# A change to a kernel

A Trainium2 kernel in raw Bass. Each change is traced through the code before it is run; then its result is given, and at the end why.

## The inputs

From the reference program:

~~~python
kernel_name = 'mk_conv_attn_hybrid_d2_conv_nhwc512_r4_e9dcb6'
~~~

The reference program's inputs, by name, type and shape:

~~~text
x: float32 [8, 48, 48, 128]
L0_conv_W_in: float32 [128, 512]
L0_conv_conv_k: float32 [3, 3, 1, 256]
L0_conv_W_xproj: float32 [256, 40]
L0_conv_W_dt: float32 [8, 256]
L0_conv_b_dt: float32 [256]
L0_conv_A_log: float32 [16]
L0_conv_Dskip: float32 [256]
L0_conv_W_dtN: float32 [256, 16]
L0_conv_b_dtN: float32 [16]
L0_conv_ln_g: float32 [256]
L0_conv_ln_b: float32 [256]
L0_conv_W_out: float32 [256, 128]
L0_conv_b_out: float32 [128]
L1_attn_norm_gamma: float32 [128]
L1_attn_w_qkv: float32 [384, 128]
L1_attn_w_out: float32 [128, 128]
L1_attn_out_gamma: float32 [128]
L1_ffn_Wg: float32 [128, 8]
L1_ffn_W1: float32 [8, 128, 384]
L1_ffn_W2: float32 [8, 384, 128]
L1_ffn_W3: float32 [8, 128, 384]
L1_ffn_b3: float32 [8, 384]
~~~

## The kernel

This version passes the check below. Parts that the changes do not touch are left out, as marked.

~~~python
from contextlib import ExitStack
import numpy as np
import concourse.bass as bass
from concourse import mybir
ALU = mybir.AluOpType
ACT = mybir.ActivationFunctionType
AX = mybir.AxisListType
# ... lines 8 to 13 stand in the diff
DI, NS, RK = 256, 16, 8
HV = DI // P
T = 384
ROWS = T // W
NC = L // T
TT = T // P
NT = L // P
JB = P // NS
NB = DI // JB
QD = 4
NH, DH = 8, 16
# ... lines 25 to 37 stand in the diff
    idx = np.arange(P)
    group = (idx[:, None] // 4 == idx[None, :] // 4).astype(np.float32) / 4
    heads = (idx[:, None] // DH == idx[None, :] // DH).astype(np.float32)
    mean = np.full((P, P), 1.0 / DI, np.float32)
# ... lines 42 to 50 stand in the diff
    with ExitStack() as ctx:
        def sb(name, shape, dt=F32):
            return ctx.enter_context(nc.sbuf_tensor(name, shape, dt))
# ... lines 54 to 60 stand in the diff
        w_z = sb("w_z", [P, DI])
        w_xp = sb("w_xp", [P, HV, RK + 2 * NS])
# ... lines 63 to 65 left out
        w_out = sb("w_out", [P, HV, D])
        b_out, ones = sb("b_out", [1, D]), sb("ones", [1, P])
        vecs = sb("vecs", [P, 16])
        w_qkv = sb("w_qkv", [P, 3 * D])
# ... lines 70 to 77 stand in the diff
        gx = sb("gx", [P, H + 2, W + 2])
        t1 = sb("t1", [P, NT, D])
        big_t = sb("big_t", [P, L])
        big_k = sb("big_k", [P, L])
        big_u = sb("big_u", [P, NT, D])
        qv = sb("qv", [P, 2, NT, D])
# ... lines 84 to 107 left out
        st = sb("st", [P, NT, 6])
        mv = sb("mv", [P, NT, 2])
        r1, r2, nb = (sb(n, [P, NT]) for n in ("r1", "r2", "nb"))
# ... lines 111 to 117 stand in the diff
        ps_dt, ps_x, ps_y, ps_conv = (psum(n) for n in ("ps_dt", "ps_x", "ps_y", "ps_conv"))
        ps_main, ps_h, ps_g, ps_sum = (psum(n) for n in ("ps_main", "ps_h", "ps_g", "ps_sum"))
        class Next:
            def __init__(self, j):
                self.j = j
        class Sem:
            def __init__(self, name, per, unit=1, first=0):
                self.sem = ctx.enter_context(nc.semaphore(name))
                self.per, self.unit, self.first = per, unit, first
            def at(self, i, k):
                if isinstance(i, Next):
                    return i.j * (self.per * self.unit) + (self.first + (self.per + k) * self.unit)
                return i * (self.per * self.unit) + (self.first + k * self.unit)
        banks = [ps_main, ps_h, ps_g, ps_sum]
        MAIN, HB, GB, SB = range(4)
# ... lines 133 to 135 left out
            scan_uses += [f"{name}{c + dc}" for name, n, dc in BESIDE if 0 <= c + dc < NC]
# ... lines 137 to 149 stand in the diff
            aux_of[name] = (b, aux_per[b])
            aux_per[b] += 1
        bank_names = ("main", "h", "g", "sum")
        aux_full = [Sem(f"{bank_names[b]}_full", aux_per[b]) for b in range(4)]
        aux_free = [Sem(f"{bank_names[b]}_free", aux_per[b], first=1) for b in range(4)]
        def aux(name):
            return banks[aux_of[name][0]]
        def free(i, name):
            b, k = aux_of[name]
            return aux_free[b].sem, aux_free[b].at(i, k)
        def full(i, name):
            b, k = aux_of[name]
            return aux_full[b].sem, aux_full[b].at(i, k + 1)
        def read(i, name):
            b, k = aux_of[name]
            return aux_free[b].sem, aux_free[b].at(i, k + 1)
        def fills(name):
            return aux_full[aux_of[name][0]].sem
        def frees(name):
            return aux_free[aux_of[name][0]].sem
# ... lines 170 to 176 left out
        SC = NB * NC
        s_const = Sem("s_const", 0)
        s_half = Sem("s_half", 0)
        s_clear, s_setup, s_rate = Sem("s_clear", 0), Sem("s_setup", 0), Sem("s_rate", 0)
# ... lines 181 to 189 left out
        s_dtread = Sem("s_dtread", SC, first=1)
        s_xrep = Sem("s_xrep", SC)
        s_xread = Sem("s_xread", SC, first=1)
# ... lines 193 to 202 left out
        s_xc = Sem("s_xc", 2 * NC, first=1)
        s_gn = Sem("s_gn", 2)
# ... lines 205 to 212 stand in the diff
        s_qexp = Sem("s_qexp", 1)
        s_q = Sem("s_q", 1)
        s_top, s_topexp = Sem("s_top", 1), Sem("s_topexp", 1)
        act_step, act_post = Sem("act_step", ACT_STEPS[0]), Sem("act_post", ACT_STEPS[1])
# ... lines 217 to 244 stand in the diff
                (state[:, 0:6, :].rearrange("p s t -> p (s t)"), a["conv_k"].broadcast_to([P, 9 * DI])),
                (w_xp[:, :, :], a["w_xp"].rearrange("(h p) n -> p h n", p=P)),
                (w_dtn[:, :, :], a["w_dtn"].rearrange("(h p) n -> p h n", p=P)),
                (w_dt[:, :], a["w_dt"]),
# ... lines 249 to 255 stand in the diff
            n_const = 16 * len(loads)
            def stack(i, c, k):
                s_full, dst_of = ((s_xstack, x_stack), (s_dtstack, dt_stack))[k]
                sp.wait_ge(s_lo.sem, s_lo.at(i, 2 * c + k + 1))
                for part in range(PARTS):
# ... lines 261 to 285 stand in the diff
            image(None, B - 1)
        @block.gpsimd
        def _(pool):
# ... lines 289 to 296 stand in the diff
                        k = NB * c + n
                        pool.wait_ge(s_state.sem, s_state.at(i, k + 1))
# ... lines 299 to 307 stand in the diff
            pe.wait_ge(s_clear.sem, N_CLEAR)
            pe.wait_ge(s_setup.sem, N_SETUP)
            def transposes(i, names, src):
                for g, name in enumerate(names):
                    pe.wait_ge(*free(i, name))
                    for k in range(TT):
                        ins = pe.transpose(aux(name)[:, P * k:P * k + P], src(TT * g + k), eye[:, :])
                    ins.then_inc(fills(name), 1)
# ... lines 316 to 318 left out
            def group_norm(i):
                for k, name in enumerate(("gm", "gv")):
                    pe.wait_ge(*free(i, name))
                    pe.wait_ge(s_gn.sem, s_gn.at(i, k + 1))
                    pe.matmul(aux(name)[:, 0:1], group[:, :], gmv[:, 2 * k:2 * k + 1], start=True, stop=True).then_inc(fills(name), 1)
            def halves(i, name, lhs, rhs, rows=P, inputs=()):
                pe.wait_ge(*free(i, name))
                for x in other_bank(name, *inputs):
                    pe.wait_ge(*read(i, x))
                for hf in range(HV):
                    ins = pe.matmul(aux(name)[0:rows, 0:T], lhs[:, hf, :], rhs[:, hf, :], start=hf == 0, stop=hf == HV - 1)
                ins.then_inc(fills(name), 1)
            def conv(i, c, hf, tap):
                if tap == 0:
                    pe.wait_ge(s_xc.sem, s_xc.at(i, 2 * c + hf))
# ... lines 334 to 398 left out
            def finish(i, c, name):
# ... lines 400 to 407 left out
                if name != "out":
                    src = y if name == "mean" else y_sq
# ... lines 410 to 443 left out
            def attend_context(i):
# ... lines 445 to 451 left out
                ins.then_inc(fills("ctx"), 1)
                pe.wait_ge(*free(i, "ctx2"))
                for x in other_bank("ctx2", "ctx"):
                    pe.wait_ge(*read(i, x))
                pe.matmul(aux("ctx2")[:, 0:D], ctx_t[:, :], w_proj[:, :], start=True, stop=True).then_inc(fills("ctx2"), 1)
            def attend_out(i):
                pe.wait_ge(s_q.sem, s_q.at(i, 1))
                transposes(i, [f"qT{g}" for g in range(NC)], lambda k: qv[:, 0, k, :])
                for g in range(NC):
                    name = f"ao{g}"
                    pe.wait_ge(*free(i, name))
                    for x in other_bank(name, "ctx2", f"qT{g}"):
                        pe.wait_ge(*read(i, x))
# ... lines 465 to 467 left out
                    ins.then_inc(fills(name), 1)
            def route(i):
                for g in range(NC):
                    name = f"uT{g}"
                    pe.wait_ge(s_xn.sem, s_xn.at(i, 2 * NC + g + 1))
                    pe.wait_ge(*free(i, name))
                    for k in range(TT):
                        ins = pe.transpose(aux(name)[:, P * k:P * k + P], big_u[:, TT * g + k, :], eye[:, :])
                    ins.then_inc(fills(name), 1)
                pe.wait_ge(*free(i, "logit"))
                for x in other_bank("logit", *(f"uT{g}" for g in range(NC))):
                    pe.wait_ge(*read(i, x))
# ... lines 480 to 503 stand in the diff
                    for tap in range(9):
                        conv(i, c, hf, tap)
            def first(i, lo, hi):
# ... lines 507 to 526 left out
            with pe.Fori(0, B - 1) as j:
# ... lines 528 to 533 left out
                first(i, 0, 6)
                attend_out(j)
                convs(i, 1)
# ... lines 537 to 560 stand in the diff
            act.wait_ge(s_rate.sem, 2)
# ... lines 562 to 566 left out
            def tie(j, ins):
                count[1] += 1
                ins.then_inc(act_post.sem, 1)
                act.wait_ge(act_post.sem, act_post.at(j, count[1]))
# ... lines 571 to 574 left out
            def evacuate(i, name, dst, src, func=ACT.Copy, **kw):
                act.wait_ge(*full(i, name))
                act.activation(dst, src, func, **kw).then_inc(frees(name), 1)
            roots = [0]
            def root(j, buf):
# ... lines 580 to 582 left out
                act.activation(buf, buf, ACT.Exp, scale=-0.5).then_inc(s_root.sem, 1)
            def load(i):
                logs()
                act.wait_ge(aux_free[MAIN].sem, aux_free[MAIN].at(i, 0))
                image = i.j + 1 if isinstance(i, Next) else i
                rows = a["x"][bass.ds(image, 1)].rearrange("o (k p) d -> p (o k) d", p=P)
# ... lines 589 to 595 stand in the diff
                    evacuate(i, f"xT{g}", gx[:, 1 + ROWS * g:1 + ROWS * g + ROWS, 1:1 + W],
                             aux(f"xT{g}")[:, 0:T].rearrange("p (r w) -> p r w", w=W))
            def group_norm(i):
                group_var = gmv[:, 5:6]
                act.wait_ge(*read(i, "gv"))
                link(i, act.activation(group_var, group_var, ACT.Ln))
                act.activation(group_var, group_var, ACT.Exp, scale=-0.5).then_inc(s_groot.sem, 1)
            def copy_conv(i, c, hf):
# ... lines 604 to 606 left out
                act.activation(xc[:, c % 3, hf, :], ps_conv[:, 0:T], ACT.Copy).then_inc(s_xc.sem, 1)
            def copy_C(i, c):
                if c >= 2:
                    act.wait_ge(s_prod.sem, s_prod.at(i, NB * (c - 1)))
                evacuate(i, f"C{c}", c_rep[:, c % 2, :], aux(f"C{c}")[:, 0:T])
            def copy_B(i, c):
                if c >= 1:
                    act.wait_ge(*read(i, f"dtN{c - 1}"))
# ... lines 615 to 621 left out
            def softplus(i, c, k):
                if k == 0:
                    act.wait_ge(*read(i, f"dt1{c}"))
# ... lines 625 to 634 left out
            def first_part(i, c, k):
# ... lines 636 to 642 left out
                src = dt if k else xc[:, c % 3]
# ... lines 644 to 684 left out
            def finish(i, c, n):
# ... lines 686 to 688 left out
                    inverse_root(i, c, n - 11)
# ... lines 690 to 701 stand in the diff
                    act.wait_ge(s_dtrep.sem, s_dtrep.at(i, k + 1))
                    if k >= 2:
                        act.wait_ge(s_state.sem, s_state.at(i, k - 1))
                    act.activation(decay[:, n % 2, :], ps_dt[:, 0:T], ACT.Exp, scale=decay_rate).then_inc(s_dtread.sem, 1)
# ... lines 706 to 719 left out
            def normalise(i, k, src, dst):
                act.wait_ge(s_coef.sem, s_coef.at(i, k + 1))
                for g in range(NC):
                    for t in range(TT * g, TT * g + TT):
                        ins = act.activation(dst[:, t, :], src[:, t, :], ACT.Identity, bias=nb[:, t:t + 1], scale=r1[:, t:t + 1])
                    ins.then_inc(s_xn.sem, 1)
# ... lines 726 to 729 left out
            def attend_project(i):
# ... lines 731 to 734 left out
                act.wait_ge(s_out.sem, s_out.at(i, 0))
# ... lines 736 to 738 left out
            def attend_context(i):
                for g in (NC - 3, NC - 2, NC - 1):
                    act.wait_ge(*read(i, f"kT{g}"))
                act.wait_ge(s_kmax.sem, s_kmax.at(i, 1))
                act.activation(big_k[:, :], big_k[:, :], ACT.Exp, bias=k_col[:, 0:1], accum_out=k_col[:, 1:2]).then_inc(s_kexp.sem, 1)
                act.wait_ge(s_qsub.sem, s_qsub.at(i, 1))
                act.activation(qv[:, 0], qv[:, 0], ACT.Exp).then_inc(s_qexp.sem, 1)
# ... lines 746 to 752 left out
            def attend_norm(i):
                root(i, r1[:, :])
                ao = big_k[:, :].rearrange("p (k d) -> p k d", d=D)
                normalise(i, 1, ao, ao)
            def route(i):
                root(i, r1[:, :])
                normalise(i, 2, acc, big_u)
                for g in range(NC):
# ... lines 761 to 766 stand in the diff
            def first(i, lo, hi):
# ... lines 768 to 786 left out
            with act.Fori(0, B - 1) as j:
# ... lines 788 to 796 left out
                first(i, 0, 6)
# ... lines 798 to 800 left out
                first(i, 6, 13)
# ... lines 802 to 810 stand in the diff
            count[:], roots[0] = (0, 0), 0
# ... lines 812 to 814 left out
            attend_context(j)
# ... lines 816 to 823 stand in the diff
        @block.vector
        def _(dve):
            dve.wait_ge(s_const.sem, n_const)
            for k, (dst, src) in enumerate(((w_b, w_xp[:, :, RK:RK + NS]), (w_c, w_xp[:, :, RK + NS:RK + 2 * NS]), (w_n, w_dtn[:, :, :]))):
                for hf in range(HV):
                    dve.tensor_copy(dst[:, hf, :].rearrange("p (n j) -> p n j", j=JB),
                                    src[:, hf, :].unsqueeze(2).broadcast_to([P, NS, JB])).then_inc(s_setup.sem, 1)
            taps = state[:, 0:6, :].rearrange("p s t -> p (s t)").rearrange("p (k d) -> p k d", d=DI)
            for tap in range(9):
                dve.tensor_tensor(w_conv[:, tap, :], y[:, 0, 0:DI], taps[:, tap, :], ALU.mult).then_inc(s_setup.sem, 1)
            dve.tensor_scalar(w_qkv[:, :], w_qkv[:, :], norm_gamma, None, ALU.mult).then_inc(s_setup.sem, 1)
            dve.tensor_copy(copy[:, :, :].rearrange("p (s b) m -> p s (b m)", s=2), prod[0:32 * PARTS, 0:2, 0:256]).then_inc(s_setup.sem, 1)
            dve.wait_ge(s_clear.sem, N_CLEAR)
            dve.wait_ge(s_setup.sem, N_SETUP)
            dve.tensor_scalar(vecs[:, 4:8], vecs[:, 4:8], 0.5, None, ALU.mult).then_inc(s_half.sem, 1)
# ... lines 839 to 843 left out
            def tie(j, ins):
                count[1] += 1
                ins.then_inc(dve_post.sem, 1)
                dve.wait_ge(dve_post.sem, dve_post.at(j, count[1]))
            def turn(i):
                for g in range(NC):
                    dve.wait_ge(*read(i, f"xT{g}"))
# ... lines 851 to 876 left out
            def project(i, c, n):
                if n in (2, 14):
                    k = 0 if n == 2 else 1
                    src = dt if k else xc[:, c % 3]
# ... lines 881 to 990 left out
            def attend_context(i):
# ... lines 992 to 1005 left out
                dve.tensor_tensor(q, q, q_max[:, :].unsqueeze(2).broadcast_to([P, NT * NH, DH]), ALU.mult).then_inc(s_q.sem, 1)
                dve.wait_ge(*full(i, "ctx"))
                dve.tensor_tensor(ctx_t[:, :], aux("ctx")[:, 0:D], heads[:, :], ALU.mult).then_inc(frees("ctx"), 1)
                dve.wait_ge(*full(i, "ctx2"))
                dve.tensor_scalar(ctx_o[:, :], aux("ctx2")[:, 0:D], k_col[:, 3:4], DH ** -0.5, ALU.mult, ALU.mult).then_inc(frees("ctx2"), 1)
            def attend_norm(i):
                for g in (NC - 3, NC - 2, NC - 1):
                    dve.wait_ge(*read(i, f"ao{g}"))
                ao = big_k[:, :].rearrange("p (k d) -> p k d", d=D)
                stats(i, 1, ao)
                dve.wait_ge(s_xn.sem, s_xn.at(i, 2 * NC))
                tie(i, dve.tensor_tensor(ao, ao, out_gamma[:, :].unsqueeze(1).broadcast_to([P, NT, D]), ALU.mult))
                tie(i, dve.tensor_tensor(acc, t1[:, :, :], ao, ALU.add))
            def route(i):
                stats(i, 2, acc)
                dve.wait_ge(*full(i, "logit"))
                dve.tensor_copy(logit[:, :, :].rearrange("p k e -> p (k e)"), aux("logit")[:, 0:NT * NE])
                for t in range(NT):
                    ins = dve.max(top[:, t, :], aux("logit")[:, NE * t:NE * t + NE])
                ins.then_inc(frees("logit"), 1)
                dve.wait_ge(*read(i, "logit"))
                dve.tensor_tensor(gw[:, 0, :], top[:, :, 1], top[:, :, 0], ALU.subtract).then_inc(s_top.sem, 1)
                for t in range(NT):
                    ins = dve.max_index(where[:, t, :], top[:, t, :], logit[:, t, :])
                tie(i, ins)
                tie(i, dve.tensor_copy(place[:, :, :], where[:, :, :]))
                dve.wait_ge(s_topexp.sem, s_topexp.at(i, 1))
                tie(i, dve.tensor_scalar(gw[:, 1, :], gw[:, 0, :], 1.0, None, ALU.add))
# ... lines 1034 to 1065 stand in the diff
            def scans(i, j):
                for c in range(NC):
                    scan(i, c, j)
                for n in range(NB):
# ... lines 1070 to 1075 left out
            with dve.Fori(0, B - 1) as j:
# ... lines 1077 to 1082 left out
                first(i, 0, 6)
                attend_norm(j)
# ... lines 1085 to 1092 stand in the diff
            count[:], roots[0] = (0, 0), 0
            attend_start(j)
# ... lines 1095 to 1104 stand in the diff
    from concourse import mybir as _mybir
    from concourse.bass_utils import run_bass_kernel_spmd as _run
    v = {k: _np.asarray(x) for k, x in v.items()}
    s, t, f = "L0_conv_", "L1_attn_", "L1_ffn_"
    halves = lambda x: x.reshape(HV, P).T
    states = lambda x: _np.repeat(x, JB).reshape(P, 1)
    arrays = {
        "x": v["x"].reshape(B, L, D), "w_in": v[s + "W_in"], "conv_k": v[s + "conv_k"].reshape(1, 9 * DI),
        "w_xp": v[s + "W_xproj"], "w_dt": v[s + "W_dt"], "w_dtn": v[s + "W_dtN"], "w_out": v[s + "W_out"],
        "b_out": v[s + "b_out"].reshape(1, D),
        "vecs": _np.concatenate([halves(v[s + "b_dt"]), halves(v[s + "Dskip"]), halves(v[s + "ln_g"]), halves(v[s + "ln_b"]),
# ... lines 1116 to 1123 stand in the diff
    given, aps = {}, {}
    for name in _ORDER:
        x = _np.ascontiguousarray(arrays[name])
# ... lines 1127 to 1132 left out
~~~

## The check

Each version is built for the chip and then run in the instruction-level simulator with its race detector on. The run must end, and the outputs must be finite and agree with the reference within bounds. A version can fail by a data race, a semaphore race, a deadlock, NaN or inf, wrong values, a read of memory that it has not written, or a refusal by the build. The simulator fills memory that was never written with NaN and refuses most reads of bytes that still belong to an earlier tile.

## Change 1, to the kernel above

~~~diff
--- before.py
+++ after.py
@@ -8,6 +8,7 @@
 F32 = mybir.dt.float32
 BF16 = mybir.dt.bfloat16
 U32 = mybir.dt.uint32
+I32 = mybir.dt.int32
 P = 128
 B, H, W, D = 8, 48, 48, 128
 L = H * W
@@ -25,13 +26,19 @@
 NE, F = 8, 384
 MF = F // P
 PARTS = 3
-N_CLEAR, N_SETUP = 3, 17
-ACT_STEPS, DVE_STEPS = (13,4), (63,45)
+N_CLEAR, N_SETUP = 4, 17
+ACT_STEPS, DVE_STEPS = (13,4), (63,58)
 BESIDE = (("dtr", 0, 1), ("dt0", 2, 1), ("dt1", 4, 1), ("mean", 7, -1), ("var", 10, -1), ("B", 12, 1), ("dtN", 14, 1),
           ("C", 16, 1), ("out", 18, -1), ("z0", 20, 1), ("z1", 24, 1))
 CONV_AT = (1, 12)
 FOLD_LAG = 3
-GROUP = 4
+TOP = 2
+NU = (TOP * L + NE * (P - 1)) // P
+NSC = TOP * NT
+TILE0, TILE_STEP, GATHER0 = NSC + 4, 3, 174
+GB_ROWS = 6
+UIN = 4
+WS = 3
 HS = 8
 def constants():
     eye = np.eye(P, dtype=np.float32)
@@ -42,9 +49,12 @@
     r = np.arange(32 * PARTS) % 32
     copy = np.stack([(r[:, None] == JB * b + idx[None, :] % JB) for b in range(4)], 1)
     fold = np.stack([(JB * b + idx[:, None] % JB == np.arange(32)[None, :]) for b in range(4)], 1)
-    iota = np.broadcast_to(np.arange(NE, dtype=np.float32), (P, NE))
+    iota = np.broadcast_to(np.arange(NU, dtype=np.float32), (P, NU))
+    before = (idx[:, None] < idx[None, :]).astype(np.float32)
+    running = np.broadcast_to(np.tile((np.arange(NT) > 0).astype(np.float32), NE), (P, NE * NT))
     return {
-        "eye": eye, "group": group, "heads": heads, "mean": mean, "iota": np.ascontiguousarray(iota),
+        "eye": eye, "group": group, "heads": heads, "mean": mean, "iota": np.ascontiguousarray(iota), "before": before,
+        "full": np.ones((P, P), np.float32), "running": np.ascontiguousarray(running),
         "copy": np.ascontiguousarray(copy.astype(np.float32)), "fold": np.ascontiguousarray(fold.astype(np.float32)),
     }
 def build(nc, a):
@@ -54,7 +64,8 @@
         def psum(name):
             return ctx.enter_context(nc.psum_tensor(name, [P, 512], F32))
         eye, group, heads, mean = (sb(n, [P, P]) for n in ("eye", "group", "heads", "mean"))
-        iota = sb("iota", [P, NE])
+        before, full_ones = sb("before", [P, P]), sb("full_ones", [P, P])
+        iota, running = sb("iota", [P, NU]), sb("running", [P, NE, NT])
         fold = sb("fold", [P, 4, 32])
         copy = sb("copy", [32 * PARTS, 4, P], BF16)
         w_conv = sb("w_conv", [P, 9, DI])
@@ -70,8 +81,7 @@
         w_proj = sb("w_proj", [P, D])
         out_gamma = sb("out_gamma", [P, D])
         w_gate = sb("w_gate", [P, NE])
-        b3 = sb("b3", [P, NE, MF])
-        w1, w3, w2 = (sb(n, [P, 2, F]) for n in ("w1", "w3", "w2"))
+        w_exp = sb("w_exp", [P, WS, 3 * F + MF])
         b_dt, d_skip, ln_g, ln_b = (vecs[:, 2 * k:2 * k + 2] for k in range(4))
         b_dtn, decay_rate, eps_ln, norm_gamma = (vecs[:, k:k + 1] for k in (8, 9, 10, 11))
         x_tok = sb("x_tok", [P, NT, D])
@@ -111,7 +121,13 @@
         q_max, q_sum = sb("q_max", [P, NT * NH]), sb("q_sum", [P, NT * NH])
         k_col = sb("k_col", [P, 4])
         ctx_t, ctx_o = sb("ctx_t", [P, D]), sb("ctx_o", [P, D])
-        logit, top, gate, pick = (sb(n, [P, NT, NE]) for n in ("logit", "top", "gate", "pick"))
+        logit, top = (sb(n, [P, NT, NE]) for n in ("logit", "top"))
+        each = [big_k[:, NE * NT * k:NE * NT * (k + 1)].rearrange("p (e t) -> p e t", e=NE) for k in range(7)]
+        chosen, (both_of, upto, earlier, rank, picked) = each[0:TOP], each[TOP:]
+        tally = sb("tally", [P, 4, NE])
+        owner = big_k[:, NE * NT * 7:NE * NT * 7 + NU * NE].rearrange("p (u e) -> p u e", e=NE)
+        tile_expert, expert_of = sb("tile_expert", [P, NU]), sb("expert_of", [P, NU], I32)
+        pos, row_of = sb("pos", [P, TOP, NT]), sb("row_of", [P, NSC], I32)
         where = sb("where", [P, NT, NE], U32)
         place = sb("place", [P, NT, NE])
         gw = sb("gw", [P, 4, NT])
@@ -137,13 +153,12 @@
         scan_uses += [f"{name}{NC - 1}" for name, n, dc in BESIDE if dc == -1]
         attn_uses = [f"xnT{g}" for g in range(NC)] + [f"kT{g}" for g in range(NC)] + [f"qv{g}" for g in range(NT // 2)]
         attn_uses += [f"ek{g}" for g in range(NC)] + ["ctx", "ctx2"] + [f"qT{g}" for g in range(NC)]
-        attn_uses += [f"ao{g}" for g in range(NC)] + [f"uT{g}" for g in range(NC)] + ["logit"]
-        MO = NE * NC * MF
+        attn_uses += [f"ao{g}" for g in range(NC)] + [f"uT{g}" for g in range(NC)] + ["logit", "rank"]
         placed = [(name, MAIN) for name in scan_uses]
         placed += [(name, (HB, GB, SB)[n % 3]) for n, name in enumerate(attn_uses)]
-        for u in range(MO):
-            placed += [(f"h{u}", HB), (f"g{u}", GB)]
-        placed += [(f"moe{g}", SB) for g in range(NE * NC)]
+        placed += [("T0", HB)]
+        for u in range(NU):
+            placed += [(f"h{u}", HB), (f"g{u}", GB), (f"moe{u}", SB)] + [(f"T{u + 1}", HB)] * (u + 1 < NU)
         aux_of = {}
         aux_per = [0] * 4
         for name, b in placed:
@@ -205,8 +220,15 @@
         s_var = Sem("s_var", 4)
         s_root = Sem("s_root", 4)
         s_groot = Sem("s_groot", 1)
-        s_htanh = Sem("s_htanh", MO)
-        s_gated = Sem("s_gated", MO)
+        s_htanh = Sem("s_htanh", NU)
+        s_sorted = Sem("s_sorted", 2)
+        s_init = Sem("s_init", 0)
+        s_scatter = Sem("s_scatter", NSC, 16)
+        in_slot = [(NU + UIN - 1 - b) // UIN for b in range(UIN)]
+        s_uload = [Sem(f"s_uload{b}", in_slot[b], 16) for b in range(UIN)]
+        s_ostore = [Sem(f"s_ostore{b}", in_slot[b], 16) for b in range(UIN)]
+        s_gather = [Sem(f"s_gather{b}", GB_ROWS, 16) for b in range(NSC // GB_ROWS)]
+        s_added = Sem("s_added", 1, first=1)
         s_coef = Sem("s_coef", 3)
         s_xn = Sem("s_xn", 3 * NC)
         s_qsub = Sem("s_qsub", 1)
@@ -217,28 +239,31 @@
         dve_step, dve_post = Sem("dve_step", DVE_STEPS[0]), Sem("dve_post", DVE_STEPS[1])
         s_kmax = Sem("s_kmax", 1)
         s_kexp = Sem("s_kexp", 1)
-        s_w = [Sem(f"s_w{b}", NE // 2, 48) for b in range(2)]
+        s_w = [Sem(f"s_w{b}", (NU + WS - 1 - b) // WS, 16) for b in range(WS)]
         s_out = Sem("s_out", 1, 16, first=16)
         acc = qv[:, 0]
-        hidden = qv[:, 1].rearrange("p k d -> p (k d)").rearrange("p (s t) -> p s t", t=T)
-        silu = big_k[:, :].rearrange("p (s t) -> p s t", t=T)
-        HID = L // T
-        SLOTS = SC + GROUP + 1
-        assert GROUP * NE * NC == SC
-        def unit_at(k):
-            return MF * (k // GROUP) + k % GROUP if k < SC and k % GROUP < MF else None
-        def sums_at(k):
-            return k // GROUP - 1 if k % GROUP == GROUP - 1 and k >= GROUP else None
-        def add_at(k):
-            return k // GROUP - 2 if k % GROUP == 0 and k >= 2 * GROUP else None
+        qv_rest = qv[:, 1].rearrange("p k d -> p (k d)").rearrange("p (s t) -> p s t", t=F)
+        HID = 4
+        hidden, silu = qv_rest[:, 0:HID], qv_rest[:, HID:HID + 2]
+        tiles = big_t[:, :].rearrange("p (s d) -> p s d", d=D)
+        u_in, u_t, u_out = tiles[:, 0:UIN], tiles[:, UIN:UIN + 3], tiles[:, UIN + 3:2 * UIN + 3]
+        gathered = (big_u[:, :, :], big_k[:, :].rearrange("p (k d) -> p k d", d=D))
+        rows_in = nc.dram_tensor("rows_in", [NU * P, D], F32, kind="Internal").ap()
+        rows_out = nc.dram_tensor("rows_out", [NU * P, D], F32, kind="Internal").ap()
+        def tile_at(k, shift):
+            u, r = divmod(k - TILE0 - shift, TILE_STEP)
+            return u if r == 0 and 0 <= u < NU else None
+        assert TILE0 + TILE_STEP * NU + 4 <= GATHER0 <= SC
         block = ctx.enter_context(nc.Block())
         n_const = 0
+        N_INIT = 16 * -(-NU // NT)
         @block.sync
         def _(sp):
             nonlocal n_const
             loads = [
                 (eye[:, :], a["eye"]), (group[:, :], a["group"]), (heads[:, :], a["heads"]), (mean[:, :], a["mean"]),
-                (iota[:, :], a["iota"]), (fold[:, :, :], a["fold"]),
+                (iota[:, :], a["iota"]), (before[:, :], a["before"]), (full_ones[:, :], a["full"]),
+                (running[:, :, :], a["running"].rearrange("p (e t) -> p e t", e=NE)), (fold[:, :, :], a["fold"]),
                 (prod[0:32 * PARTS, 0:2, 0:256].rearrange("p s t -> p s t"),
                  a["copy"].rearrange("p (s b) m -> p s (b m)", s=2)),
                 (y[:, 0, 0:DI], a["w_in"][:, 0:DI]), (w_z[:, :], a["w_in"][:, DI:2 * DI]),
@@ -249,7 +274,7 @@
                 (w_out[:, :, :], a["w_out"].rearrange("(h p) n -> p h n", p=P)),
                 (b_out[:, :], a["b_out"]), (vecs[:, 0:10], a["vecs"]), (vecs[:, 11:12], a["norm_gamma"]),
                 (w_qkv[:, :], a["w_qkv"]), (w_proj[:, :], a["w_proj"]), (out_gamma[:, :], a["out_gamma"].broadcast_to([P, D])),
-                (w_gate[:, :], a["w_gate"]), (b3[:, :, :], a["b3"]),
+                (w_gate[:, :], a["w_gate"]),
             ]
             for dst, src in loads:
                 sp.dma_start(dst, src).then_inc(s_const.sem, 16)
@@ -261,25 +286,33 @@
                     for q in range(QD):
                         dst = dst_of[32 * part:32 * part + 32, c % 2].rearrange("p (h q) t -> p h q t", q=QD)[:, :, q, :]
                         sp.dma_start(dst, parts[32 * q:32 * q + 32, part]).then_inc(s_full.sem, 16)
-            def weights(j, e):
-                if e < 2:
-                    sp.wait_ge(aux_free[SB].sem, aux_free[SB].at(j, 0))
-                else:
-                    sp.wait_ge(*read(j, f"moe{NC * (e - 1) - 1}"))
-                for dst, src in ((w1, a["w1"]), (w3, a["w3"])):
-                    sp.dma_start(dst[:, e % 2, :], src[e]).then_inc(s_w[e % 2].sem, 16)
-                sp.dma_start(w2[:, e % 2, :].rearrange("p (m d) -> p m d", m=MF),
-                             a["w2"][e].rearrange("(m p) d -> p m d", p=P)).then_inc(s_w[e % 2].sem, 16)
+            def load_tile(j, u):
+                if u == 0:
+                    sp.wait_ge(s_scatter.sem, s_scatter.at(j, NSC))
+                if u >= UIN:
+                    sp.wait_ge(*full(j, f"T{u - UIN}"))
+                sp.dma_start(u_in[:, u % UIN, :], rows_in[P * u:P * u + P, :]).then_inc(s_uload[u % UIN].sem, 16)
+            def store_tile(j, u):
+                if u == 0:
+                    sp.wait_ge(s_added.sem, s_added.at(j, 0))
+                sp.wait_ge(*read(j, f"moe{u}"))
+                sp.dma_start(rows_out[P * u:P * u + P, :], u_out[:, u % UIN, :]).then_inc(s_ostore[u % UIN].sem, 16)
             def image(i, j):
                 for k in range(-NB, SC):
                     c, n = k // NB + 1, k % NB
-                    if j is not None and k == -NB:
-                        weights(j, 0)
-                        weights(j, 1)
                     if i is not None and c < NC and n in (6, 17):
                         stack(i, c, 0 if n == 6 else 1)
-                    if j is not None and k >= SC // NE and k % (SC // NE) == 6 and k // (SC // NE) + 1 < NE:
-                        weights(j, k // (SC // NE) + 1)
+                    if j is not None:
+                        if tile_at(k, -4) is not None:
+                            load_tile(j, tile_at(k, -4))
+                        if tile_at(k, 4) is not None:
+                            store_tile(j, tile_at(k, 4))
+            sp.wait_ge(s_clear.sem, N_CLEAR)
+            zeros = rows_in.rearrange("(k p) d -> p k d", p=P)
+            for k in range(0, NU, NT):
+                n = min(NT, NU - k)
+                sp.dma_start(zeros[:, k:k + n, :], big_u[:, 0:n, :]).then_inc(s_init.sem, 16)
+            sp.wait_ge(s_init.sem, N_INIT)
             image(0, None)
             with sp.Fori(0, B - 1) as j:
                 image(Next(j), j)
@@ -289,8 +322,27 @@
             pool.memset(gx[:, :, :], 0.0).then_inc(s_clear.sem, 1)
             pool.memset(ones[:, :], 1.0).then_inc(s_clear.sem, 1)
             pool.memset(eps_ln, 1e-5).then_inc(s_clear.sem, 1)
+            pool.memset(big_u[:, :, :], 0.0).then_inc(s_clear.sem, 1)
             pool.wait_ge(s_clear.sem, N_CLEAR)
-            def products(i):
+            pool.wait_ge(s_init.sem, N_INIT)
+            def scatter(j, g):
+                if g == 0:
+                    pool.wait_ge(s_xn.sem, s_xn.at(j, 3 * NC))
+                    pool.wait_ge(s_sorted.sem, s_sorted.at(j, 2))
+                pool.indirect_dma_start(rows_in, bass.IndirectOffsetOnAxis(ap=row_of[:, g:g + 1], axis=0),
+                                        big_u[:, g % NT, :], None).then_inc(s_scatter.sem, 16)
+            def gather(j, g):
+                if g == 0:
+                    for b in range(UIN):
+                        pool.wait_ge(s_ostore[b].sem, s_ostore[b].at(j, in_slot[b]))
+                pool.indirect_dma_start(gathered[g // NT][:, g % NT, :], None, rows_out,
+                                        bass.IndirectOffsetOnAxis(ap=row_of[:, g:g + 1], axis=0)).then_inc(s_gather[g // GB_ROWS].sem, 16)
+            def experts(j, k):
+                if k < NSC:
+                    scatter(j, k)
+                if 0 <= k - GATHER0 < NSC:
+                    gather(j, k - GATHER0)
+            def products(i, j):
                 for c in range(NC):
                     pool.wait_ge(*read(i, f"C{c}"))
                     for n in range(NB):
@@ -299,9 +351,15 @@
                         if k >= HS:
                             pool.wait_ge(s_fold.sem, s_fold.at(i, (k - HS) // QD + 1))
                         pool.tensor_tensor(prod[:, n % HS, :], state[:, n % HS, :], c_rep[:, c % 2, :], ALU.mult).then_inc(s_prod.sem, 1)
-            products(0)
+                        if j is not None:
+                            experts(j, k)
+            products(0, None)
             with pool.Fori(0, B - 1) as j:
-                products(Next(j))
+                products(Next(j), j)
+                for k in range(SC, GATHER0 + NSC):
+                    experts(j, k)
+            for k in range(GATHER0 + NSC):
+                experts(B - 1, k)
         @block.tensor
         def _(pe):
             pe.wait_ge(s_const.sem, n_const)
@@ -480,24 +538,38 @@
                 for k in range(NT):
                     ins = pe.matmul(aux("logit")[:, NE * k:NE * k + NE], big_t[:, P * k:P * k + P], w_gate[:, :], start=True, stop=True)
                 ins.then_inc(fills("logit"), 1)
+            def sort(i):
+                pe.wait_ge(s_sorted.sem, s_sorted.at(i, 1))
+                pe.wait_ge(*free(i, "rank"))
+                o = aux("rank")[:, 0:NE * NT]
+                pe.matmul(o, before[:, :], both_of[:, :, :], start=True, stop=False)
+                pe.matmul(o, full_ones[:, :], earlier[:, :, :], start=False, stop=True)
+                pe.matmul(aux("rank")[:, NE * NT:NE * NT + NE], full_ones[:, :], upto[:, :, NT - 1],
+                          start=True, stop=True).then_inc(fills("rank"), 1)
             def experts(j, k):
-                u, s = unit_at(k), sums_at(k)
+                u = tile_at(k, 0)
                 if u is not None:
-                    e, g, m = u // (NC * MF), u // MF % NC, u % MF
-                    if u % (NC * MF) == 0:
-                        pe.wait_ge(s_w[e % 2].sem, s_w[e % 2].at(j, e // 2 + 1))
-                    for name, w in ((f"h{u}", w1), (f"g{u}", w3)):
+                    pe.wait_ge(*read(j, f"T{u}"))
+                    pe.wait_ge(s_w[u % WS].sem, s_w[u % WS].at(j, u // WS + 1))
+                    for name, o in ((f"h{u}", 0), (f"g{u}", F)):
                         pe.wait_ge(*free(j, name))
-                        pe.matmul(aux(name)[:, 0:T], w[:, e % 2, P * m:P * m + P], big_t[:, T * g:T * g + T],
-                                  start=True, stop=True).then_inc(fills(name), 1)
-                if s is not None:
-                    e, name = s // NC, f"moe{s}"
+                        for m in range(MF):
+                            ins = pe.matmul(aux(name)[:, P * m:P * m + P], w_exp[:, u % WS, o + P * m:o + P * m + P],
+                                            u_t[:, u % 3, :], start=True, stop=True)
+                        ins.then_inc(fills(name), 1)
+                u = tile_at(k, -2)
+                if u is not None:
+                    pe.wait_ge(s_uload[u % UIN].sem, s_uload[u % UIN].at(j, u // UIN + 1))
+                    pe.wait_ge(*free(j, f"T{u}"))
+                    pe.transpose(aux(f"T{u}")[:, 0:P], u_in[:, u % UIN, :], eye[:, :]).then_inc(fills(f"T{u}"), 1)
+                u = tile_at(k, 2)
+                if u is not None:
+                    name = f"moe{u}"
                     pe.wait_ge(*free(j, name))
-                    pe.wait_ge(*read(j, f"g{MF * s + MF - 1}"))
-                    for t in range(TT):
-                        for m in range(MF):
-                            ins = pe.matmul(aux(name)[:, P * t:P * t + P], hidden[:, (MF * s + m) % HID, P * t:P * t + P],
-                                            w2[:, e % 2, P * m:P * m + P], start=m == 0, stop=m == MF - 1)
+                    pe.wait_ge(*read(j, f"g{u}"))
+                    for m in range(MF):
+                        ins = pe.matmul(aux(name)[:, 0:P], hidden[:, u % HID, P * m:P * m + P],
+                                        w_exp[:, u % WS, 2 * F + P * m:2 * F + P * m + P], start=m == 0, stop=m == MF - 1)
                     ins.then_inc(fills(name), 1)
             def convs(i, c):
                 for hf in range(HV):
@@ -537,24 +609,25 @@
                 first(i, 6, 13)
                 route(j)
                 first(i, 13, NB)
+                sort(j)
                 scans(i, j)
-                for k in range(SC, SLOTS):
-                    experts(j, k)
             j = B - 1
             attend_project(j)
             attend_context(j)
             attend_out(j)
             route(j)
-            for k in range(SLOTS):
+            sort(j)
+            for k in range(SC):
                 experts(j, k)
         @block.scalar
         def _(act):
-            for s in (*aux_free, s_dtread, s_xread, s_xc, s_out):
+            for s in (s_added, *aux_free, s_dtread, s_xread, s_xc, s_out):
                 act.sem_inc(s.sem, s.first)
             act.wait_ge(s_const.sem, n_const)
             act.wait_ge(s_clear.sem, N_CLEAR)
             act.wait_ge(s_setup.sem, N_SETUP)
             act.wait_ge(s_half.sem, 1)
+            act.wait_ge(s_init.sem, N_INIT)
             act.activation(y_rs[:, 0:1], decay_rate, ACT.Exp).then_inc(s_rate.sem, 1)
             act.wait_ge(s_rate.sem, 1)
             act.activation(decay_rate, y_rs[:, 0:1], ACT.Copy, scale=-1.0).then_inc(s_rate.sem, 1)
@@ -589,7 +662,7 @@
                 for c in range(NC):
                     act.dma_start(x_tok[:, TT * c:TT * c + TT, :], rows[:, TT * c:TT * c + TT, :]).then_inc(s_x.sem, 16)
             def store(j):
-                act.wait_ge(aux_free[SB].sem, aux_free[SB].at(j, aux_per[SB]))
+                act.wait_ge(s_added.sem, s_added.at(j, 1))
                 act.dma_start(a["out"][bass.ds(j, 1)].rearrange("o (k p) d -> p (o k) d", p=P), acc).then_inc(s_out.sem, 16)
             def turn(i):
                 for g in range(NC):
@@ -690,12 +763,28 @@
                 if n == 14:
                     affine(i, c)
             def experts(j, k):
-                u = unit_at(k)
+                u = tile_at(k, -5)
                 if u is not None:
+                    e = act.value_load(expert_of[0:1, u:u + 1], min_val=0, max_val=NE - 1)
+                    if u < WS:
+                        act.wait_ge(aux_free[SB].sem, aux_free[SB].at(j, 0))
+                    else:
+                        act.wait_ge(*full(j, f"moe{u - WS}"))
+                    act.dma_start(w_exp[:, u % WS, :], a["w_exp"][bass.ds(e, 1)].rearrange("o p f -> p (o f)")).then_inc(s_w[u % WS].sem, 16)
+                u = tile_at(k, 0)
+                if u is not None:
+                    act.wait_ge(*full(j, f"h{u}"))
                     if u >= 2:
                         act.wait_ge(*read(j, f"g{u - 2}"))
-                    act.wait_ge(*full(j, f"h{u}"))
-                    act.activation(silu[:, u % 2, :], aux(f"h{u}")[:, 0:T], ACT.Tanh, scale=0.5).then_inc(s_htanh.sem, 1)
+                    act.activation(silu[:, u % 2, :], aux(f"h{u}")[:, 0:F], ACT.Tanh, scale=0.5).then_inc(s_htanh.sem, 1)
+                u = tile_at(k, -1)
+                if u is not None:
+                    evacuate(j, f"T{u}", u_t[:, u % 3, :], aux(f"T{u}")[:, 0:P])
+                u = tile_at(k, 3)
+                if u is not None:
+                    if u >= UIN:
+                        act.wait_ge(s_ostore[u % UIN].sem, s_ostore[u % UIN].at(j, u // UIN))
+                    evacuate(j, f"moe{u}", u_out[:, u % UIN, :], aux(f"moe{u}")[:, 0:P])
             def scan(i, c, j):
                 for n in range(NB):
                     k = NB * c + n
@@ -761,6 +850,8 @@
                     evacuate(i, f"uT{g}", big_t[:, T * g:T * g + T], aux(f"uT{g}")[:, 0:T])
                 act.wait_ge(s_top.sem, s_top.at(i, 1))
                 act.activation(gw[:, 0, :], gw[:, 0, :], ACT.Exp).then_inc(s_topexp.sem, 1)
+            def sort(i):
+                act.wait_ge(s_sorted.sem, s_sorted.at(i, 2))
             def convs(i, c):
                 for hf in range(HV):
                     copy_conv(i, c, hf)
@@ -802,9 +893,8 @@
                 route(j)
                 tanhs()
                 first(i, 13, NB)
+                sort(j)
                 scans(i, j)
-                for k in range(SC, SLOTS):
-                    experts(j, k)
                 store(j)
             assert count == [ACT_STEPS[0], ACT_STEPS[1]], count
             j = B - 1
@@ -816,8 +906,9 @@
             attend_out(j)
             attend_norm(j)
             route(j)
+            sort(j)
             tanhs()
-            for k in range(SLOTS):
+            for k in range(SC):
                 experts(j, k)
             store(j)
             act.wait_ge(s_out.sem, 16 * (B + 1))
@@ -1034,32 +1125,60 @@
                 tie(i, dve.reciprocal(gw[:, 2, :], gw[:, 1, :]))
                 tie(i, dve.tensor_scalar(gw[:, 2, :], gw[:, 2, :], 0.5, None, ALU.mult))
                 tie(i, dve.tensor_tensor(gw[:, 3, :], gw[:, 2, :], gw[:, 0, :], ALU.mult))
-                for k, dst in enumerate((gate, pick)):
-                    tie(i, dve.tensor_tensor(dst[:, :, :], place[:, :, k:k + 1].broadcast_to([P, NT, NE]),
-                                              iota[:, :].unsqueeze(1).broadcast_to([P, NT, NE]), ALU.is_equal))
-                    tie(i, dve.tensor_tensor(dst[:, :, :], dst[:, :, :], gw[:, 2 + k, :].unsqueeze(2).broadcast_to([P, NT, NE]), ALU.mult))
-                tie(i, dve.tensor_tensor(gate[:, :, :], gate[:, :, :], pick[:, :, :], ALU.add))
+                for k in range(TOP):
+                    ins = dve.tensor_tensor(chosen[k], place[:, :, k].unsqueeze(1).broadcast_to([P, NE, NT]),
+                                            iota[:, 0:NE].unsqueeze(2).broadcast_to([P, NE, NT]), ALU.is_equal)
+                    tie(i, ins)
+                tie(i, dve.tensor_tensor(both_of[:, :, :], chosen[0], chosen[1], ALU.add))
+                flat = lambda v: v[:, :, :].rearrange("p e t -> p (e t)")
+                tie(i, dve.tensor_tensor_scan(flat(upto), flat(running), flat(both_of), 0.0, ALU.mult, ALU.add))
+                dve.tensor_tensor(earlier[:, :, :], upto[:, :, :], both_of[:, :, :], ALU.subtract).then_inc(s_sorted.sem, 1)
+            def sort(i):
+                dve.wait_ge(*full(i, "rank"))
+                tie(i, dve.tensor_copy(tally[:, 0, :], aux("rank")[:, NE * NT:NE * NT + NE]))
+                tie(i, dve.tensor_scalar(tally[:, 3, :], tally[:, 0, :], 1.0 / P, None, ALU.mult))
+                tie(i, dve.tensor_tensor(picked[:, :, :], tally[:, 3, :].unsqueeze(2).broadcast_to([P, NE, NT]),
+                                         iota[:, 0:NT].unsqueeze(1).broadcast_to([P, NE, NT]), ALU.is_gt))
+                tie(i, dve.tensor_reduce(tally[:, 1, :], picked[:, :, :], AX.X, ALU.add))
+                tie(i, dve.tensor_tensor_scan(tally[:, 2, :], full_ones[:, 0:NE], tally[:, 1, :], 0.0, ALU.mult, ALU.add))
+                tie(i, dve.tensor_tensor(tally[:, 3, :], tally[:, 2, :], tally[:, 1, :], ALU.subtract))
+                tie(i, dve.tensor_scalar(tally[:, 3, :], tally[:, 3, :], float(P), None, ALU.mult))
+                dve.tensor_tensor(rank[:, :, :], aux("rank")[:, 0:NE * NT].rearrange("p (e t) -> p e t", e=NE),
+                                  tally[:, 3, :].unsqueeze(2).broadcast_to([P, NE, NT]), ALU.add).then_inc(frees("rank"), 1)
+                dve.wait_ge(*read(i, "rank"))
+                for k in range(TOP):
+                    tie(i, dve.tensor_tensor(picked[:, :, :], chosen[k], rank[:, :, :], ALU.mult))
+                    tie(i, dve.tensor_reduce(pos[:, k, :], picked[:, :, :].rearrange("p e t -> p t e"), AX.X, ALU.add))
+                tie(i, dve.tensor_copy(row_of[:, :], pos[:, :, :].rearrange("p k t -> p (k t)")))
+                tie(i, dve.tensor_tensor(owner[:, :, :], iota[:, :].unsqueeze(2).broadcast_to([P, NU, NE]),
+                                         tally[:, 2, :].unsqueeze(1).broadcast_to([P, NU, NE]), ALU.is_ge))
+                tie(i, dve.tensor_reduce(tile_expert[:, :], owner[:, :, :], AX.X, ALU.add))
+                dve.tensor_scalar(expert_of[:, :], tile_expert[:, :], float(NE - 1), None, ALU.min).then_inc(s_sorted.sem, 1)
             def experts(j, k):
-                u, s = unit_at(k), add_at(k)
+                u = tile_at(k, 0)
                 if u is not None:
-                    e, m = u // (NC * MF), u % MF
                     dve.wait_ge(s_htanh.sem, s_htanh.at(j, u + 1))
-                    dve.scalar_tensor_tensor(out=silu[:, u % 2, :], in0=silu[:, u % 2, :], scalar=1.0, in1=aux(f"h{u}")[:, 0:T],
+                    dve.scalar_tensor_tensor(out=silu[:, u % 2, :], in0=silu[:, u % 2, :], scalar=1.0, in1=aux(f"h{u}")[:, 0:F],
                                              op0=ALU.add, op1=ALU.mult).then_inc(frees(f"h{u}"), 1)
                     dve.wait_ge(*full(j, f"g{u}"))
                     dve.wait_ge(*read(j, f"h{u}"))
                     if u >= HID:
-                        dve.wait_ge(*full(j, f"moe{u // MF - HID // MF}"))
-                    dve.scalar_tensor_tensor(out=hidden[:, u % HID, :], in0=aux(f"g{u}")[:, 0:T], scalar=b3[:, e, m:m + 1],
-                                             in1=silu[:, u % 2, :], op0=ALU.add, op1=ALU.mult).then_inc(frees(f"g{u}"), 1)
-                if s is not None:
-                    e, g, name = s // NC, s % NC, f"moe{s}"
-                    dve.wait_ge(*full(j, name))
-                    for n in range(TT):
-                        t = TT * g + n
-                        ins = dve.scalar_tensor_tensor(out=acc[:, t, :], in0=aux(name)[:, P * n:P * n + P], scalar=gate[:, t, e:e + 1],
-                                                       in1=acc[:, t, :], op0=ALU.mult, op1=ALU.add)
-                    ins.then_inc(frees(name), 1)
+                        dve.wait_ge(*full(j, f"moe{u - HID}"))
+                    for m in range(MF):
+                        o = slice(P * m, P * m + P)
+                        ins = dve.scalar_tensor_tensor(out=hidden[:, u % HID, o], in0=aux(f"g{u}")[:, o],
+                                                       scalar=w_exp[:, u % WS, 3 * F + m:3 * F + m + 1],
+                                                       in1=silu[:, u % 2, o], op0=ALU.add, op1=ALU.mult)
+                    ins.then_inc(frees(f"g{u}"), 1)
+                g = k - GATHER0 - GB_ROWS - 1
+                if 0 <= g < NSC:
+                    n, t = g // NT, g % NT
+                    if g % GB_ROWS == 0:
+                        dve.wait_ge(s_gather[g // GB_ROWS].sem, s_gather[g // GB_ROWS].at(j, GB_ROWS))
+                    ins = dve.scalar_tensor_tensor(out=acc[:, t, :], in0=gathered[n][:, t, :], scalar=gw[:, 2 + n, t:t + 1],
+                                                   in1=acc[:, t, :], op0=ALU.mult, op1=ALU.add)
+                    if g == NSC - 1:
+                        ins.then_inc(s_added.sem, 1)
             def first(i, lo, hi):
                 for n in range(lo, hi):
                     project(i, 0, n)
@@ -1085,8 +1204,9 @@
                 first(i, 6, 13)
                 route(j)
                 first(i, 13, NB)
+                sort(j)
                 scans(i, j)
-                for k in range(SC, SLOTS):
+                for k in range(SC, GATHER0 + NSC + GB_ROWS + 1):
                     experts(j, k)
             assert count == [DVE_STEPS[0], DVE_STEPS[1]], count
             j = B - 1
@@ -1095,10 +1215,11 @@
             attend_context(j)
             attend_norm(j)
             route(j)
-            for k in range(SLOTS):
+            sort(j)
+            for k in range(GATHER0 + NSC + GB_ROWS + 1):
                 experts(j, k)
 _ORDER = ["x", "w_in", "conv_k", "w_xp", "w_dt", "w_dtn", "w_out", "b_out", "vecs", "norm_gamma", "w_qkv", "w_proj",
-          "out_gamma", "w_gate", "w1", "w2", "w3", "b3", "eye", "group", "heads", "mean", "iota", "copy", "fold"]
+          "out_gamma", "w_gate", "w_exp", "before", "full", "running", "eye", "group", "heads", "mean", "iota", "copy", "fold"]
 def kernel(**v):
     import numpy as _np
     import concourse.bacc as _bacc
@@ -1116,8 +1237,8 @@
                                  states(v[s + "b_dtN"]), states(v[s + "A_log"])], axis=1),
         "norm_gamma": v[t + "norm_gamma"].reshape(P, 1), "w_qkv": v[t + "w_qkv"].T, "w_proj": v[t + "w_out"].T,
         "out_gamma": v[t + "out_gamma"].reshape(1, D), "w_gate": v[f + "Wg"],
-        "w1": v[f + "W1"], "w2": v[f + "W2"], "w3": v[f + "W3"],
-        "b3": v[f + "b3"].reshape(NE, MF, P).transpose(2, 0, 1),
+        "w_exp": _np.concatenate([v[f + "W1"], v[f + "W3"], v[f + "W2"].reshape(NE, MF, P, D).transpose(0, 2, 1, 3).reshape(NE, P, F),
+                                  v[f + "b3"].reshape(NE, MF, P).transpose(0, 2, 1)], axis=2),
         **constants(),
     }
     nc = _bacc.Bacc("TRN2", target_bir_lowering=False, num_devices=1, dynamic_dma_scratch_size=4096)
~~~

### Trace

1. Hunks in order.
- Constants: N_CLEAR 4, DVE_STEPS (63,58), TOP, NU, NSC, TILE0=40, GATHER0=174.
- `constants`: wider iota, plus before, full and running.
- SBUF: `before`, `full_ones`, `running`, one `w_exp` for w1/w2/w3/b3, sort buffers inside `big_k`, `expert_of`, `row_of`.
- Banks: "rank" and T{u} in HB, h in HB, g in GB, moe in SB.
- Semaphores: s_sorted, s_init, s_scatter, s_uload, s_ostore, s_gather, s_added, and s_w per slot.
- Aliases: hidden/silu in `qv[:,1]`; u_in/u_t/u_out in `big_t`; gathered in `big_u`/`big_k`; DRAM rows_in/rows_out.
- SP: zeroing, tile loads and stores. Pool: scatters and gathers. PE: `sort`, new `experts`. ACT: weight loads by expert, evacuations. DVE: ranking, `experts`, final adds. Host: packed `w_exp`.

2. Numbers. L=2304, NT=18, NB=32, NC=6, SC=192. NU=(4608+1016)//128=43, which is the largest sum of per-expert ceilings. NSC=36. The assert reads 40+129+4=173 <= 174 <= 192 and holds. in_slot is 11,11,11,10, sum 43. s_w counts are 15,14,14, sum 43. N_INIT is 16*3, and the zeroing loop issues k=0,18,36. All agree.

3. Does DVE's tie count match 58? Five are removed (four for gate/pick, one add). Route gains 4 (chosen twice, both_of, upto). Sort gains 7 before `rank`, 4 in the TOP loop and 3 after it. 45-5+4+14=58.

4. Is the rank arithmetic right? `before` has k<m, so the first matmul counts lower partitions of the same t; `full_ones` times `earlier` adds all earlier t. The second has start=False in the same bank, with no start=True between. The total goes into columns 144..151 afterwards with start=True, which by the Trainium skill clears bits over the bank but not data. No group is open then, so the 144 ranks survive. `running` is zero at t=0, so the scan restarts per expert. Tiles per expert counts t with count/128 > t, a ceiling, at most 18 since count <= L. Rows are base*128+rank, unique.

5. Bank order. attn_uses puts logit at 47 (SB) and rank at 48 (HB), then T0,h0,T1,h1 in HB. PE issues T0 at k=38, h0 at 40, T1 at 41, moe0 at 42, h1 at 43, T2 at 44. That is the placed order. T1 waits for DVE's free of h0; h1 waits for ACT's free of T1. No second order exists in HB.

6. Can the engines wait on each other? ACT evacuates T0 at 39, does tanh h0 at 40, T1 at 42, then tanh h1 and moe0 at 43. PE's h1 at 43 does not need moe0's evacuation; moe1 at 45 does. Weight load u=3 on ACT at k=44 waits `full(j, "moe0")`, issued by PE at 42. SP's load 0 at k=36 waits all 36 scatters, the last by Pool after state 36; the chunk-1 stacks were issued by SP at k=6 and 17. SP's last store is at 170, and Pool's first gather at 174 waits for it. The printed part has no cycle.

7. Slot reuse. u_in waits `full T{u-4}`; u_t slot u%3 is rewritten after T{u+3} full, which PE signals after h{u}; u_out waits s_ostore at u//4; w_exp waits moe{u-3} full, which follows DVE's bias read through g's free; hidden waits moe{u-4}; silu waits read g{u-2}. Each line is printed.

8. Across images. rows_in is rescattered only after Pool's gathers, which waited every ostore and so every load. rows_out is overwritten only after `s_added.at(j, 0)`. ACT's `store` waits s_added, so its next writes to big_u, big_t and big_k come after the adds. Padding rows begin as zeros: big_u is memset, SP waits N_CLEAR, and ACT and Pool wait N_INIT. No unwritten row is read.

9. Semaphore sharing. Six gathers share one s_gather, but DVE waits for all 96, so partial counts do not matter. s_scatter is waited only at its full 576 per image. Every pending increment is needed for the value waited.

10. Gates. silu holds twice its value, gw is halved, and expert results are added with gw[:,2] and gw[:,3]. Packed W2 columns 2F+128m+d match the PE slice; b3 at 3F+m matches DVE's. Values agree.

11. The final adds. `in1=acc[:, t, :]` and `out=acc[:, t, :]` run for g=0..35 with t=g%18, so add g+18 reads what add g wrote, on the same engine. Which line waits between them? In `experts`, only `dve.wait_ge(s_gather[...])` at each sixth g, a Pool DMA count. Add g runs at k=181+g, so g=11 runs at k=192, after the scans, and g=29 at k=210.

12. Could s_gather carry the order indirectly? In the loop Pool waits s_state up to 192 before gathers 18 and later, so DVE work before its state 192 is covered, roughly adds g<=10. Adds 11..17 come afterwards, and Pool's tail loop `for k in range(SC, GATHER0 + NSC)` waits on nothing from DVE. For g=17 and g=35 no increment lies between: the only then_inc is at g==NSC-1. For the last image, Pool has no s_state wait at all, so even g=0 and g=18 lack an edge.

13. Does issue order on DVE suffice? The Trainium skill says the pipeline drain does not make a same-engine read-after-write safe and that a semaphore is what orders it, though one intervening op also cleared it on silicon; here 17 lie between. The printed kernel puts a tie or a wait on other DVE read-after-write pairs, including the short sort steps. The removed adds had `full(moe{s})`, which carried DVE's previous free back through PE; that edge went with the removed block. Whether the detector credits distance cannot be closed from the page.

14. Operands. Gather and scatter are SWDGE with [P,1] int32 offsets; `rank` is read from PSUM by DVE with one PSUM input; GpSimd touches no PSUM. The SBUF total cannot be formed; growth is about 5.9 KB.

15. Weighing: sort, banks, slots and counts hold. The one open place is the unordered acc chain of g and g+18 on DVE. If the detector asks for a semaphore there, a data race on acc is reported first; values would probably be right anyway. Forecast: data race, with a pass close behind.

Verdict before the run: it fails with a data race (chance of passing: 46 in 100).

### Result

The version failed with a data race.

~~~text
RaceCondition: Single-core race (core 0)
READ(qv) without proper synchronization with prior op WRITE(qv) which is DVE instruction #1435, but this READ is only synchronized with DVE instructions through #1433.
Prior Instruction I-19343 : DVE TensorScalarPtr out=[dt.float32@qv_set+1408:[[4608, 128], [1, 128]]] in=[dt.float32@big_u_set+1408:[[2304, 128], [1, 128]], dt.float32@gw_set+47:[[72, 128], [1, 1]], dt.float32@qv_set+1408:[[4608, 128], [1, 128]]] op0=AluOpType.mult reverse0=False op1=AluOpType.add reverse1=False apply_transpose=False is_tensor_scalar_addr=False is_scalar_tensor_tensor=True is_tensor_tensor_scan=False negate_second_output=False 
Current Instruction I-19364 : DVE TensorScalarPtr out=[dt.float32@qv_set+1408:[[4608, 128], [1, 128]]] in=[dt.float32@big_k_set+1408:[[2304, 128], [1, 128]], dt.float32@gw_set+65:[[72, 128], [1, 1]], dt.float32@qv_set+1408:[[4608, 128], [1, 128]]] op0=AluOpType.mult reverse0=False op1=AluOpType.add reverse1=False apply_transpose=False is_tensor_scalar_addr=False is_scalar_tensor_tensor=True is_tensor_tensor_scan=False negate_second_output=False 
~~~

## Trying a fix

Steps 11 and 12 found this. `qv_set+1408` is `acc[:, 11, :]`: DVE #1435 is add g=11 from `big_u`, I-19364 is g=29 from `big_k`, covered only through #1433. The second round needs one DVE completion wait; tying g=17 covers every earlier add.

~~~diff
--- before.py
+++ after.py
@@ -28,5 +28,5 @@
 PARTS = 3
 N_CLEAR, N_SETUP = 4, 17
-ACT_STEPS, DVE_STEPS = (13,4), (63,58)
+ACT_STEPS, DVE_STEPS = (13,4), (63,59)
 BESIDE = (("dtr", 0, 1), ("dt0", 2, 1), ("dt1", 4, 1), ("mean", 7, -1), ("var", 10, -1), ("B", 12, 1), ("dtN", 14, 1),
           ("C", 16, 1), ("out", 18, -1), ("z0", 20, 1), ("z1", 24, 1))
@@ -1178,4 +1178,6 @@
                     ins = dve.scalar_tensor_tensor(out=acc[:, t, :], in0=gathered[n][:, t, :], scalar=gw[:, 2 + n, t:t + 1],
                                                    in1=acc[:, t, :], op0=ALU.mult, op1=ALU.add)
+                    if g == NT - 1:
+                        tie(j, ins)
                     if g == NSC - 1:
                         ins.then_inc(s_added.sem, 1)
~~~

The tie at g=17 increments `dve_post` and waits before g=18 is issued, so both rounds are ordered in every image. Add 17 falls at k=198, after the scans and after the ties of `sort`, once per image in the loop and in the tail. The count becomes 59, as declared. The tied instruction carries no other increment. The remaining risk is a fault that shows only later, in a following image or in the values. Chance of passing: 84 in 100.

The patched version passed the check.

The run confirms that the tie after add 17, with `DVE_STEPS` at 59, removes the race and that the check finds no second fault behind it; the patched version was not run on a chip. The patch cures the fault: it adds a completion edge from each first-round add to its partner in the second round. It gives up only the freedom to start add 18 before add 17 has completed, and no part of the change.

## Why change 1 failed

The deciding rule, which the message bears out: the detector wants a wait or an explicit drain even between two DVE instructions when one reads what the other wrote. The Trainium skill's Vector engine page agrees that the drain does not order a same-engine read-after-write.

Before the change, the wait on `full(moe{s})` carried DVE's previous free back through PE.

On a chip harm is unlikely: the same page measured that one intervening DVE op removes the stale read, and 17 adds intervene here (not run).

The trace in hindsight. The forecast of a data race was right. Steps 11 and 12 decided it and hold: they paired g with g+18, placed the adds at their k, and put the indirect cover at "roughly adds g<=10".

Step 13's doubt is settled: the detector gives no credit for 17 intervening adds. Step 12's edge through `s_state` likely rests on left-out DVE scan lines. The message fits a cover that ends before add 11, but it does not say which wait carries that cover. Its remark that the last image lacks even the edge from add 0 to add 18 was not shown separately; the tie covers that too. The patched version supports the trace's other closures in the simulator.

To carry over. When one engine reads what it wrote itself, as in a second accumulation into the same slices, look for a semaphore path from each write to its later read, and follow any indirect path to the last element it covers, since DMA waits alone need not carry it.
